# A change to a kernel

A Trainium2 kernel in Tile. Each change is traced through the code before it is run; then its result is given, and at the end why.

## The inputs

From the reference program:

~~~python
kernel_name = 'mk_gnn_ffn_d4_gnn_r8_32a928'
~~~

The reference program's inputs, by name, type and shape:

~~~text
x: float32 [256, 768]
src: int32 [4096]
dst: int32 [4096]
edge_type_3: int32 [4096]
L0_gnn_query_embs: float32 [8, 64, 768]
L0_gnn_W_rel1: float32 [3, 768, 768]
L0_gnn_W_root1: float32 [768, 768]
L0_gnn_b1: float32 [768]
L0_gnn_W_rel2: float32 [3, 768, 768]
L0_gnn_W_root2: float32 [768, 768]
L0_gnn_b2: float32 [768]
L0_gnn_Wg: float32 [768, 1536]
L0_gnn_bg: float32 [768]
L0_gnn_Wq: float32 [768, 1536]
L0_gnn_bq: float32 [768]
L0_ffn_g1: float32 [768]
L0_ffn_b1: float32 [768]
L0_ffn_g2: float32 [768]
L0_ffn_b2: float32 [768]
L0_ffn_Wr: float32 [768]
L0_ffn_br: float32 []
L0_ffn_Wq: float32 [768, 768]
L0_ffn_bq: float32 [768]
L0_ffn_Wk: float32 [768, 768]
L0_ffn_bk: float32 [768]
L0_ffn_Wv: float32 [768, 768]
L0_ffn_bv: float32 [768]
L0_ffn_Wo: float32 [768, 768]
L0_ffn_bo: float32 [768]
L0_ffn_Wm: float32 [768, 768]
L0_ffn_bm: float32 [768]
L0_ffn_W1: float32 [768, 384]
L0_ffn_bf1: float32 [384]
L0_ffn_W2: float32 [384, 768]
L0_ffn_bf2: float32 [768]
L1_gnn_W1: float32 [768, 1024]
L1_gnn_a_src1: float32 [4, 256]
L1_gnn_a_dst1: float32 [4, 256]
L1_gnn_b1: float32 [1024]
L1_gnn_g1: float32 [1024]
L1_gnn_be1: float32 [1024]
L1_gnn_Wr1: float32 [768, 1024]
L1_gnn_br1: float32 [1024]
L1_gnn_W2: float32 [1024, 768]
L1_gnn_a_src2: float32 [1, 768]
L1_gnn_a_dst2: float32 [1, 768]
L1_gnn_b2: float32 [768]
L1_gnn_g2: float32 [768]
L1_gnn_be2: float32 [768]
L1_gnn_Wr2: float32 [1024, 768]
L1_gnn_br2: float32 [768]
L1_ffn_Wr: float32 [8, 768]
L1_ffn_Wi: float32 [8, 384, 768]
L1_ffn_bi: float32 [8, 384]
L1_ffn_Wo: float32 [8, 768, 384]
L1_ffn_bo: float32 [8, 768]
L2_gnn_W1: float32 [1024, 768]
L2_gnn_att_src1: float32 [8, 128]
L2_gnn_att_dst1: float32 [8, 128]
L2_gnn_b1: float32 [1024]
L2_gnn_W2: float32 [768, 1024]
L2_gnn_att_src2: float32 [1, 768]
L2_gnn_att_dst2: float32 [1, 768]
L2_gnn_b2: float32 [768]
L2_ffn_gate_w: float32 [8, 768]
L2_ffn_gate_b: float32 [8]
L2_ffn_W1: float32 [8, 768, 768]
L2_ffn_B1: float32 [8, 768]
L2_ffn_W3: float32 [8, 768, 768]
L2_ffn_B3: float32 [8, 768]
L2_ffn_W2: float32 [8, 384, 768]
L2_ffn_B2: float32 [8, 768]
L2_ffn_Ws1: float32 [768, 768]
L2_ffn_Bs1: float32 [768]
L2_ffn_Ws3: float32 [768, 768]
L2_ffn_Bs3: float32 [768]
L2_ffn_Ws2: float32 [384, 768]
L2_ffn_Bs2: float32 [768]
L3_gnn_W: float32 [64, 64]
L3_gnn_attn_l: float32 [1, 12, 64]
L3_gnn_attn_r: float32 [1, 12, 64]
L3_gnn_W_res: float32 [64, 64]
L3_ffn_W_qkv: float32 [2304, 768]
L3_ffn_b_qkv: float32 [2304]
L3_ffn_W_gate: float32 [8, 768]
L3_ffn_b_gate: float32 [8]
L3_ffn_A: float32 [8, 16, 768]
L3_ffn_B_lora: float32 [8, 2304, 16]
L3_ffn_W_proj: float32 [768, 768]
L3_ffn_b_proj: float32 [768]
~~~

## The kernel

This version passes the check below. Parts that the changes do not touch are left out, as marked.

~~~python
from contextlib import ExitStack
import concourse.bass as bass
import concourse.tile as tile
from concourse import mybir
from concourse._compat import with_exitstack
from concourse.masks import make_identity
F32 = mybir.dt.float32
BF16 = mybir.dt.bfloat16
F16 = mybir.dt.float16
I32 = mybir.dt.int32
AF = mybir.ActivationFunctionType
OP = mybir.AluOpType
# ... lines 13 to 15 left out
P = 128
N = 256
NC = 2
D = 768
KD = D // P
NE = 4096
NREL = 3
NB, LQ = 8, 64
RING, PIECE = 8, 3 * D
# ... lines 25 to 35 left out
COL_AT = {}
# ... lines 37 to 41 left out
SMALL_AT = {}
# ... lines 43 to 47 left out
def graph_ffn_stack_kernel(ctx: ExitStack, tc: tile.TileContext, a: dict, out: bass.AP):
    nc = tc.nc
    const = ctx.enter_context(tc.tile_pool(name="const", bufs=1))
    small = ctx.enter_context(tc.tile_pool(name="small", bufs=2))
    wpool = ctx.enter_context(tc.tile_pool(name="weights", bufs=RING))
# ... lines 53 to 57 left out
    def bank(name="ps"):
        turn[0] += 1
        return one_bank(("al", "sd", "al", "qy")[turn[0] % 4], name)
# ... lines 61 to 64 left out
        return psacc.tile([P, 2, 512], F32, tag="acc", name=name)
    def st(shape, name, dtype=F32, bufs=2):
        return small.tile(shape, dtype, tag=name, name=name, bufs=bufs)
    def load_piece(pool, src, name, tag="w", bufs=None):
        kc, M = src.shape[0] // P, src.shape[1]
        t = pool.tile([P, PIECE], F32, tag=tag, name=name, bufs=bufs)[:, :kc * M].rearrange("p (c n) -> p c n", c=kc)
        nc.sync.dma_start(t, src.rearrange("(c p) n -> p c n", p=P))
        return t
# ... lines 73 to 77 left out
    pin = tc.keep_in_program_order
    def mm_t(ps, w, lo, xT, kcs, start=True, stop=True, fixed=False):
# ... lines 80 to 83 left out
    def mm_n(acc, w, xT, kcs, c, m, stop=True):
# ... lines 85 to 100 left out
    def col(name, i):
        at = COL_AT[name] + i
# ... lines 103 to 106 left out
    ident = const.tile([P, P], F32, name="ident")
# ... lines 108 to 136 left out
    def rank_mask(v, n, k, name):
# ... lines 138 to 140 left out
        own = v[:, :, :, None].to_broadcast([P, NC, n, n])
# ... lines 142 to 147 left out
        mask = st([P, NC, n], name)
        nc.vector.tensor_scalar(mask, rank, float(k), None, op0=OP.is_lt)
# ... lines 150 to 163 left out
        ps = bank("ps_router")
# ... lines 165 to 171 left out
    def attention(pool, qT, kT, v, ctxT):
# ... lines 173 to 192 left out
        def mix(hp, pr):
# ... lines 194 to 207 left out
        ahead = [weigh(0), weigh(1)]
# ... lines 209 to 218 left out
    def gat(pool, xl, H, C, a2, cnt, neg, clamp, post, by_pair, ready=None, spread=None, fill=None):
# ... lines 220 to 223 left out
        spreads, zs, rs, pts, tps, accs, due = {}, {}, {}, {}, {}, {}, []
# ... lines 225 to 268 left out
        def mix(h, d):
            if d not in accs:
                accs[d] = acc2("gat_acc")
            for lo in range(h * C, (h + w) * C, wide):
                i, at, j = lo // half, lo % half, lo // C - h
# ... lines 274 to 308 left out
    def scaled(dst, acc, r, C, H, hs, d, plus):
# ... lines 310 to 313 left out
        for h in hs:
            i, at, s = h * C // half, h * C % half, slice(h * C, (h + 1) * C)
# ... lines 316 to 327 left out
    held = ctx.enter_context(tc.tile_pool(name="keep", bufs=1, space=bass.MemoryType.DRAM))
    def bias_store(pool, name, n, w):
        at, m = COL_AT[name], w * 8 * n
        ps = bank("ps_b")
# ... lines 332 to 355 left out
    kept = held.tile([P, NC, N], F32, name="kept")
    dram = rel_ctx.enter_context(tc.tile_pool(name="dram", bufs=2, space=bass.MemoryType.DRAM))
    with tc.tile_pool(name="g0", bufs=1) as g0, tc.tile_pool(name="g0t", bufs=2) as g0t, \
            tc.tile_pool(name="g0s", bufs=3) as g0s, tc.tile_pool(name="g0w", bufs=5) as g0w:
# ... lines 360 to 364 left out
        xn = wtile("xn", (NC, D))
        hT = feature_tile("xT")
        ahead = [spread_of(x, D, c) for c in range(NC)]
# ... lines 368 to 387 left out
        pieces = [(r, c, i) for r in range(NREL) for c in range(NC) for i in range(2)]
        with tc.tile_pool(name="graph", bufs=1) as gp, tc.tile_pool(name="onehot", bufs=5) as oh:
# ... lines 390 to 401 left out
            accs = [acc2(f"cnt_acc{s}") for s in range(NC)]
            last = NE // P - 1
# ... lines 404 to 534 left out
        def blend(hT, qiT, nT, qy, c):
            cs = slice(c * P, (c + 1) * P)
            als = []
            def take():
                for i in range(2):
                    als.append(g0s.tile([P, 576], F32, tag="stg", name="al")[:, :384])
                    pin(nc.scalar.copy(als[i], al_ps[c][i]))
            first, gap = (3, 9) if c == 0 else (2, 1)
            later(1, take)
            for t in range(3):
                ks = slice(t * 2, t * 2 + 2)
                at = 256 if c == 0 or t != 1 else 0
# ... lines 547 to 561 left out
                def mix(th=th, old=old, new=new, sg=sg):
# ... lines 563 to 588 left out
        for layer in range(2):
# ... lines 590 to 593 left out
            gT = feature_tile("gT")
# ... lines 595 to 638 left out
            def total(b, f, g):
# ... lines 640 to 644 left out
            waiting, before = [], None
            for n, (b, f) in enumerate(units):
                q = qT[:, f, b * LQ:(b + 1) * LQ]
                if n % 3 == 2:
                    at = (n // 3) % 4 * LQ
# ... lines 650 to 652 left out
                if n % 3 != 2:
                    pin(nc.gpsimd.tensor_tensor(g, g, q[:, None, :].to_broadcast([P, NPB, LQ]), OP.mult))
                    waiting.append((b, f, g))
# ... lines 656 to 662 left out
                before = late[1]
# ... lines 664 to 667 left out
            hT, more = nT, []
            if layer == 0:
# ... lines 670 to 672 left out
                more = [(r, c, i) for c in range(NC) for r in range(NREL) for i in range(2)]
# ... lines 674 to 687 left out
    rows = ctx.enter_context(tc.tile_pool(name="rows", bufs=5))
    masks = ctx.enter_context(tc.tile_pool(name="masks", bufs=1))
# ... lines 690 to 692 left out
    cnt1 = masks.tile([P, NC, N], F32, name="cnt1")
# ... lines 694 to 703 left out
    with tc.tile_pool(name="f0", bufs=4) as f0, tc.tile_pool(name="f0t", bufs=5) as f0t, \
            tc.tile_pool(name="f0a", bufs=3) as f0a:
# ... lines 706 to 715 left out
        ahead = [spread_of(hs, D, c) for c in range(NC)]
# ... lines 717 to 719 left out
        before = f0a.tile([P, NC, N], F32, name="before", bufs=1)
# ... lines 721 to 724 left out
        ps = bank("ps_score")[:, :N]
# ... lines 726 to 728 left out
        at = SMALL_AT["L0_ffn_br"]
        nc.scalar.activation(sc, ps, AF.Sigmoid, bias=smalls[:, at:at + 1])
        own = f0a.tile([P, NC], F32, name="own", bufs=1)
        mask = f0a.tile([P, NC], F32, name="mask", bufs=1)
        keep = f0a.tile([P, NC], F32, name="keep", bufs=1)
        wcol = f0a.tile([P, NC], F32, name="wcol", bufs=1)
        for c in range(NC):
            t1 = f0a.tile([P, N], F32, name="t1", bufs=2)
            t2 = f0a.tile([P, N], F32, name="t2", bufs=2)
            nc.vector.tensor_tensor(t1[:, :P], sc[:, c * P:(c + 1) * P], ident, OP.mult)
            nc.vector.tensor_reduce(own[:, c:c + 1], t1[:, :P], AX.X, OP.add)
            nc.vector.tensor_scalar(t1, sc, own[:, c:c + 1], None, op0=OP.is_lt)
            nc.vector.scalar_tensor_tensor(t2, sc, own[:, c:c + 1], before[:, c, :], op0=OP.is_equal, op1=OP.mult)
            nc.vector.tensor_tensor(t1, t1, t2, OP.add)
            nc.vector.tensor_reduce(mask[:, c:c + 1], t1, AX.X, OP.add)
        top = float(max(1, int(round(0.15 * N))))
        nc.vector.tensor_scalar(keep, mask, top, None, op0=OP.is_ge)
        nc.vector.tensor_scalar(mask, mask, top, None, op0=OP.is_lt)
# ... lines 747 to 750 left out
        nc.vector.tensor_scalar(wcol, own, tot, None, op0=OP.mult)
        ps = bank("ps_pool")
# ... lines 753 to 759 left out
        for dst, wn in ((aT, "L0_ffn_Wq"), (kT, "L0_ffn_Wk")):
            w = load_w(a[wn], "w_qk")
            for o in range(KD):
                ps = bank("ps_qk")[:, :N]
                mm_t(ps, w, o * P, nT, KD)
                if dst is aT:
# ... lines 766 to 777 left out
        nc.vector.tensor_scalar(neg, cnt, 0.0, -BIG, op0=OP.is_equal, op1=OP.mult)
        nc.vector.tensor_copy(cnt1, cnt)
        for d in range(NC):
            nc.vector.tensor_tensor(cnt1[:, d, d * P:(d + 1) * P], cnt[:, d, d * P:(d + 1) * P], ident, OP.add)
        nc.vector.tensor_scalar(neg1, cnt1, 0.0, -BIG, op0=OP.is_equal, op1=OP.mult)
# ... lines 783 to 788 left out
        for c in range(NC):
# ... lines 790 to 792 left out
            nc.vector.tensor_scalar(ao[:, c, :], ao[:, c, :], mask[:, c:c + 1], None, op0=OP.mult)
# ... lines 794 to 798 left out
        accs = []
        for c in range(NC):
            accs.append(acc2("m_acc"))
            mm_n(accs[c], w, mT, KD, c, D)
        for c in range(NC):
            acc = accs[c]
# ... lines 805 to 811 left out
        for o in range(3):
            ps = bank("ps_f1")[:, :N]
# ... lines 814 to 820 left out
        xn = normed()
        for c in range(NC):
# ... lines 823 to 825 left out
            norm(x, xn, D, c)
    def plan(tiles):
        base, room, jump, more = [0] * 8, [0] * 8, [0] * 8, []
        for u, parts in enumerate(tiles):
            at = u * P
            for r, first, n in parts:
                if first == 0:
                    base[r] = at
                assert base[r] + first == at
                room[r] += n
                at += n
        for r in range(8):
            if room[r] < min(N, 2 * N // (r + 1)):
                jump[r] = (len(tiles) + len(more)) * P - room[r] - base[r]
                more.append(r)
        return base, room, jump, more
    def ranked(pool, mask):
        def tmp(shape, name, dtype=F32):
            return pool.tile(shape, dtype, name=name)
        ps = bank("ps_pos")
        for c in range(NC):
            for q in range(c + 1):
                pin(nc.tensor.matmul(ps[:, c * 8:(c + 1) * 8], upper if q == c else ones, mask[:, q, :],
                                     start=q == 0, stop=q == c))
        for q in range(NC):
            pin(nc.tensor.matmul(ps[:, 16:24], ones, mask[:, q, :], start=q == 0, stop=q == NC - 1))
        known = tmp([P, 24], "known")
        nc.vector.tensor_copy(known, ps[:, :24])
        total = known[:, 16:24]
        gt, eq = tmp([P, 8, 8], "rank_gt"), tmp([P, 8, 8], "rank_eq")
        other = total[:, None, :].to_broadcast([P, 8, 8])
        own = total[:, :, None].to_broadcast([P, 8, 8])
        nc.vector.tensor_tensor(gt, other, own, OP.is_gt)
        nc.vector.tensor_tensor(eq, other, own, OP.is_equal)
# ... lines 860 to 863 left out
        is_r = tmp([P, 8, 8], "is_r")
        nc.vector.scalar_tensor_tensor(is_r, rank[:, None, :].to_broadcast([P, 8, 8]), float(P),
                                       by_128[:, :, None].to_broadcast([P, 8, 8]), op0=OP.mult, op1=OP.is_equal)
        nc.vector.tensor_tensor(gt, is_r, by_128[:, None, :].to_broadcast([P, 8, 8]), OP.mult)
# ... lines 868 to 870 left out
        return known[:, :16].rearrange("p (c e) -> p c e", c=NC), total, is_r, who
    def dispatch(pool, plan_t, mask, before, total, is_r):
# ... lines 873 to 875 left out
        for i in range(3):
            nc.vector.tensor_tensor(q[:, i], is_r.rearrange("p r e -> p e r"),
                                    plan_t[:, i, None, :].to_broadcast([P, 8, 8]), OP.mult)
        of = tmp([P, 3, 8], "of_expert")
        nc.vector.tensor_reduce(of, q, AX.X, OP.add)
        full = tmp([P, 8], "over_e")
        nc.vector.tensor_tensor(full, total, of[:, 1], OP.is_gt)
        any_f = tmp([P, 1], "over_f")
        nc.vector.tensor_reduce(any_f, full, AX.X, OP.max)
        over = tmp([P, 1], "over", I32)
        nc.vector.tensor_copy(over, any_f)
        base, room, jump = (of[:, i, None, :].to_broadcast([P, NC, 8]) for i in range(3))
        v = tmp([P, NC, 8], "row_v")
        nc.vector.tensor_tensor(v, before, room, OP.is_ge)
        nc.vector.tensor_tensor(v, v, jump, OP.mult)
        nc.vector.tensor_tensor(v, v, base, OP.add)
        nc.vector.tensor_tensor(v, v, before, OP.add)
        lo, hi = tmp([P, NC, 8], "row_lo"), tmp([P, NC, 8], "row_hi")
        nc.vector.scalar_tensor_tensor(lo, mask, -8192.0, v, op0=OP.mult, op1=OP.add)
        nc.vector.scalar_tensor_tensor(hi, mask, 8192.0, v, op0=OP.mult, op1=OP.add)
        ends = tmp([P, NC, 2], "row_ends")
        nc.vector.tensor_reduce(ends[:, :, 0], lo, AX.X, OP.min)
        nc.vector.tensor_reduce(ends[:, :, 1], hi, AX.X, OP.max)
# ... lines 899 to 926 stand in the diff
            return rows, weights, mixT
        is_e = tmp([72, 8], "is_e", BF16)
        t = tmp([72, 8, 8], "is_e8")
        nc.vector.tensor_tensor(t, is_r[:72], sel[:, None, :].to_broadcast([72, 8, 8]), OP.mult)
        with nc.allow_low_precision("sums of one 1 and seven 0"):
            nc.vector.tensor_reduce(is_e, t, AX.X, OP.add)
        return places, is_e, over, rest
    def find(pool, places, first, n, name):
        hot = wide("hot").bitcast(BF16).rearrange("p (q m) -> p q m", q=4)[:, :, :n * P]
        for c in range(NC):
            for j in range(2):
                nc.vector.tensor_scalar(hot[:, c * 2 + j, :], count_up[:, :n * P], float(first), places[:, c, j:j + 1],
                                        op0=OP.add, op1=OP.is_equal)
        ps = bank("ps_slot")
        for u in range(n):
            for q in range(4):
                pin(nc.tensor.matmul(ps[:, u:u + 1], hot[:, q, u * P:(u + 1) * P], token[:, q // 2:q // 2 + 1],
                                     start=q == 0, stop=q == 3))
        slots = pool.tile([P, n], I32, name=name)
        nc.vector.tensor_copy(slots, ps[:, :n])
        return slots
    def down_t(acc, gT, w, c, cwT, b):
        for i in range(2):
            for k in range(3):
                pin(nc.tensor.matmul(acc[:, i, :384], gT[:, k, c * P:(c + 1) * P], w(k, i * 384, (i + 1) * 384),
# ... lines 952 to 954 left out
    def take_rows(dst, table, index):
        nc.gpsimd.indirect_dma_start(dst, None, table, bass.IndirectOffsetOnAxis(index, 0))
    def tile_t(pool, xg, name):
        t = pool.tile([P, KD, P], F32, name=name)
        for k in range(0, KD, 3):
            ps = bank("ps_xg")[:, :384].rearrange("p (k n) -> p k n", k=3)
            for j in range(3):
                pin(nc.tensor.transpose(ps[:, j, :], xg[:, (k + j) * P:(k + j + 1) * P], ident))
            nc.scalar.copy(t[:, k:k + 3, :], ps)
        return t
    def first_rows(pool, places, name):
        at = pool.tile([P, NC, P], F32, name="first_at")
        for c in range(NC):
            nc.vector.tensor_scalar(at[:, c, :], count_up[:, :P], places[:, c, 0:1], None, op0=OP.is_equal)
            nc.vector.scalar_tensor_tensor(at[:, c, :], count_up[:, :P], places[:, c, 1:2], at[:, c, :],
                                           op0=OP.is_equal, op1=OP.add)
        t = pool.tile([P, KD, P], F32, name=name)
        for k in range(0, KD, 3):
            ps = bank("ps_xg")[:, :384].rearrange("p (k n) -> p k n", k=3)
            for j in range(3):
                for c in range(NC):
                    pin(nc.tensor.matmul(ps[:, j, :], xn[:, c, (k + j) * P:(k + j + 1) * P], at[:, c, :],
                                         start=c == 0, stop=c == NC - 1))
            nc.scalar.copy(t[:, k:k + 3, :], ps)
        return t
    def by_parts(ps, parts, xT, k, ws, lo, hi, start, stop):
        at = 0
        for r, _, n in parts:
            pin(nc.tensor.matmul(ps[at:at + n, :], xT[:, k, at:at + n], ws[r](k, lo, hi), start=start, stop=stop))
            at += n
    def down_tile(gT, ws, parts, y):
        for i in range(2):
            ps = bank("ps_y")[:, :384]
            for k in range(3):
                by_parts(ps, parts, gT, k, ws, i * 384, (i + 1) * 384, k == 0, k == 2)
            nc.scalar.copy(y[:, i * 384:(i + 1) * 384], ps)
    def add_rows(gathered, ys, rows, weights):
        table = ys.rearrange("u p d -> (u p) d")
        for c in range(NC):
            for j in range(2):
# ... lines 995 to 1006 stand in the diff
    moe = ctx.enter_context(tc.tile_pool(name="moe", bufs=1))
    sel = moe.tile([72, 8], F32, name="sel")
    b13 = moe.tile([72, 2, D], BF16, name="b13_rows")
    bi = moe.tile([72, 1, 384], BF16, name="bi_rows")
    def pick(pool, is_e, parts):
        t = pool.tile([72, P], BF16, name="own")
        at = 0
        for r, _, n in parts:
            nc.vector.tensor_copy(t[:, at:at + n], is_e[:, r:r + 1].to_broadcast([72, n]))
            at += n
        return t
    def turned(pool, g):
        gT = pool.tile([P, 3, P], F32, name="g_turned")
        ps = bank("ps_g")[:, :384].rearrange("p (k n) -> p k n", k=3)
        for k in range(3):
            pin(nc.tensor.transpose(ps[:, k, :], g[:, k * P:(k + 1) * P], ident))
        nc.scalar.copy(gT, ps)
        return gT
    def finish(pool, to, gT, ws, parts):
        y = pool.tile([P, D], F32, tag="y", name="y")
        down_tile(gT, ws, parts, y)
        if to is not None:
            nc.scalar.dma_start(to, y)
        return y
    def nth(who, r):
        return nc.values_load(who[0:1, r:r + 1], [SP], min_val=0, max_val=7, **UNCHECKED)
# ... lines 1033 to 1040 stand in the diff
                    return
                loaded[key] = load()
                keys.append(key)
                at[0] += 1
        def done(*keys):
            freed.update(keys)
            pump()
        return loaded, pump, done
# ... lines 1049 to 1054 stand in the diff
    ones = moe.tile([P, P], F32, name="ones")
    count_up = moe.tile([P, 7 * P], F16, name="count_up")
    token = moe.tile([P, NC], BF16, name="token")
    by_128 = moe.tile([P, 8], F32, name="by_128")
    def constants(pool):
# ... lines 1060 to 1066 stand in the diff
                    if r == 0 or value != values[r - 1]:
                        nc.gpsimd.memset(plans[i][:, j, r:], float(value))
        nc.vector.memset(sel, 0.0)
        for g in range(3):
            r = slice(g * 32, g * 32 + 8)
            nc.vector.tensor_copy(sel[r], ident[r, g * 32:g * 32 + 8])
# ... lines 1073 to 1075 left out
        nc.vector.tensor_copy(count_up, up_i)
# ... lines 1077 to 1085 left out
    with tc.tile_pool(name="g1", bufs=1) as g1, tc.tile_pool(name="g1a", bufs=2) as g1a:
# ... lines 1087 to 1089 left out
        turn_chunk(xn, h0T, KD, 0)
        turn_chunk(xn, h0T, KD, 1)
# ... lines 1092 to 1099 left out
        for c in range(NC):
            acc = acc2("xl_acc")
            mm_n(acc, w, h0T, KD, c, hc)
            for i in range(2):
                nc.scalar.copy(xl[:, c, i * 512:(i + 1) * 512], acc[:, i, :])
# ... lines 1105 to 1109 left out
        def put(c, acc):
            nc.scalar.copy(halves(r1[:, c, :]), acc)
# ... lines 1112 to 1119 left out
        gat(g1a, xl, 4, 256, a2, cnt1, neg1, OP.add, post, False, fill=fill,
# ... lines 1121 to 1124 left out
        ahead = [spread_of(h1, hc, c) for c in range(NC)]
# ... lines 1126 to 1129 left out
        for c in range(NC):
            norm(h1, h1, hc, c, g_row, b_row, ahead[c])
            nc.vector.scalar_tensor_tensor(h1[:, c, :], h1[:, c, :], 0.0, r1[:, c, :], op0=OP.max, op1=OP.add)
        for c in range(NC):
# ... lines 1134 to 1136 left out
            nc.scalar.copy(halves(xl2[:, c, :]), acc[:, :, :384])
# ... lines 1138 to 1157 left out
        gat(g1a, xl2, 1, D, a2, cnt1, neg1, OP.add, post, False, fill=fill,
# ... lines 1159 to 1161 left out
        xn = normed()
        for c in range(NC):
            norm(x, xn, D, c)
    def add_acc(acc, c):
        nc.vector.tensor_tensor(halves(x[:, c, :]), acc[:, :, :384], halves(x[:, c, :]), OP.add)
    def weights_t(pool, cw, n, name):
        cwT = pool.tile([n, N], F32, name=name)
        nc.vector.memset(cwT, 1.0)
        ps = bank("ps_cw")
        for c in range(NC):
            nc.tensor.transpose(ps[:8, c * P:(c + 1) * P], cw[:, c, :], ident)
        nc.vector.tensor_copy(cwT[:8, :], ps[:8, :N])
        return cwT
    with tc.tile_pool(name="f1", bufs=1) as f1, tc.tile_pool(name="f1a", bufs=2) as f1a:
        table = held.tile([N, D], F32, name="table1")
        nc.gpsimd.dma_start(table.rearrange("(c p) d -> p c d", p=P), xn)
        xT = f1.tile([P, KD, N], F32, name="xT2")
        for c in range(NC):
            turn_chunk(xn, xT, KD, c)
        bo = f1.tile([8, D], F32, name="bo1")
        nc.gpsimd.dma_start(bo, a["L1_ffn_bo"])
# ... lines 1183 to 1195 stand in the diff
            return f1a.tile([P, D], F32, tag="rows", name=name, bufs=4)
        ys = results[0]
        def take(index):
            xg = gathered("xg")
            take_rows(xg, table, index)
            return xg
        def views(parts, kind):
            return {r: (lambda k, lo, hi, t=loaded[r, kind]: t[:, k, lo:hi]) for r, _, _ in parts}
        def up(xgT, parts, own):
            ps = acc2("up_acc")[:, 0, :384]
            pin(nc.tensor.matmul(ps, own, bi[:, 0, :], start=True, stop=False))
            ws = views(parts, "wi")
            for k in range(KD):
                by_parts(ps, parts, xgT, k, ws, 0, 384, False, k == KD - 1)
            g = f1a.tile([P, 384], F32, name="g1")
            nc.scalar.activation(g, ps, AF.Gelu)
            return g
        last_use = {}
        for u, parts in enumerate(TILES1):
            for r, _, _ in parts:
                last_use[r] = u
# ... lines 1217 to 1234 stand in the diff
        cwT = weights_t(f1, cw, 8, "cwT1")
        end = len(TILES1) - 1
        last = None
# ... lines 1238 to 1257 stand in the diff
            accs.append(acc2("moe_acc"))
# ... lines 1259 to 1265 stand in the diff
        xT = g2.tile([P, 8, N], F32, tag="t", name="xT3")[:, :KD, :]
        w = load_w(a["L2_gnn_W1T"], "w_g3")
        xl = g2.tile([P, NC, hc], F32, tag="l", name="xl3")
        asrc, adst, b1 = row("L2_gnn_att_src1"), row("L2_gnn_att_dst1"), row("L2_gnn_b1")
        a2 = st([P, 2, NC, 8], "gat_a8")
        for c in range(NC):
            turn_chunk(xn, xT, KD, c)
        for c in range(NC):
            acc = acc2("xl3_acc")
            mm_n(acc, w, xT, KD, c, hc)
            for i in range(2):
                nc.scalar.copy(xl[:, c, i * 512:(i + 1) * 512], acc[:, i, :])
# ... lines 1278 to 1294 left out
        for c in range(NC):
            acc = acc2("xl4_acc")
            mm_n(acc, w, h1T, 8, c, D)
            nc.scalar.copy(halves(xl2[:, c, :]), acc[:, :, :384])
            if c == 0:
                dots(g2a, a2, xl2, 0, 1, D, (asrc, adst), (0,))
        xn = normed()
        def post(d, hs, acc, rs):
            scaled(x, acc, rs, D, 1, hs, d, x[:, d, :])
            norm(x, xn, D, d)
        gat(g2a, xl2, 1, D, a2, cnt, neg, OP.add, post, False,
            ready=lambda h: dots(g2a, a2, xl2, 1, 1, D, (asrc, adst), (0,)))
    with tc.tile_pool(name="f2", bufs=1) as f2, tc.tile_pool(name="f2a", bufs=2) as f2a:
        table = held.tile([N, D], F32, name="table2")
        nc.gpsimd.dma_start(table.rearrange("(c p) d -> p c d", p=P), xn)
        xT = f2.tile([P, KD, N], F32, name="xT4")
        for c in range(NC):
            turn_chunk(xn, xT, KD, c)
        b2 = f2.tile([9, D], F32, name="b2")
        nc.gpsimd.dma_start(b2[0:8, :], a["L2_ffn_B2"])
        nc.gpsimd.dma_start(b2[8:9, :], a["L2_ffn_Bs2"].partition_broadcast(1))
        cw = router(xT, a["L2_ffn_gate_wT"])
        def up(o, w1, w3, xT, n, b1, b3, gT):
            p1, p3 = (bank(f"ps_e{i}")[:, :2 * n].rearrange("p (k n) -> p k n", k=2) for i in range(2))
# ... lines 1319 to 1321 left out
            h = f2a.tile([P, 2, 384], F32, tag="h2", name="hsw")[:, :, :n]
# ... lines 1323 to 1329 left out
            sgm = f2a.tile([P, 384], F32, tag="sgm2", name="sgm")[:, :n]
            nc.scalar.activation(sgm, h[:, 0, :], AF.Sigmoid, scale=1.702)
            nc.vector.scalar_tensor_tensor(gT[:, o, :], h[:, 1, :], 1.0, h[:, 0, :], op0=OP.add, op1=OP.mult)
            nc.vector.tensor_tensor(gT[:, o, :], gT[:, o, :], sgm, OP.mult)
        ws = [load_w(a[n], "w_s") for n in ("L2_ffn_Ws1", "L2_ffn_Ws3")]
        gs = f2.tile([P, 3, N], F32, name="gs")
        def up_shared(o):
            up(o, *ws, xT, N, lambda i: col("L2_ffn_Bs1", i), lambda i: col("L2_ffn_Bs3", i), gs)
        softmax8(cw)
        normalize8(cw)
        at = SMALL_AT["L2_ffn_gate_b"]
        s8 = st([P, NC, 8], "s8")
        nc.vector.tensor_tensor(s8, cw, smalls[:, None, at:at + 8].to_broadcast([P, NC, 8]), OP.add)
        sg = st([P, NC, 4], "sg")
        nc.vector.tensor_reduce(sg, s8.rearrange("p c (g j) -> p c g j", g=4), AX.X, OP.add)
        gm = rank_mask(sg, 4, 2, "mask4")
        gneg = st([P, NC, 4], "gneg")
        nc.vector.tensor_scalar(gneg, gm, 1.0, BIG, op0=OP.subtract, op1=OP.mult)
        s4 = s8.rearrange("p c (g j) -> p (c g) j", g=4)
        for t, op in ((gm, OP.mult), (gneg, OP.add)):
            nc.vector.tensor_tensor(s4, s4, t.rearrange("p c g -> p (c g)")[:, :, None].to_broadcast([P, NC * 4, 2]), op)
# ... lines 1351 to 1361 stand in the diff
            if kind == "2":
                return load_piece(f2a, src, "w_down", "down", DOWN)
            h = int(kind[1])
            src = src[h * 384:(h + 1) * 384, :]
            if ring is not None:
                return load_piece(f2a, src, "w_down", "down", DOWN)
            return load_piece(wpool, src, "w_e")
        DOWN, pieces = 3, []
        for parts in TILES2:
            for kind in ("10", "11", "30", "31", "2"):
                for r, first, _ in parts:
# ... lines 1373 to 1380 stand in the diff
        ys = results[1]
        def take(index):
            xg = gathered("xg")
            take_rows(xg, table, index)
            return xg
        last_use = {}
        for u, parts in enumerate(TILES2):
            for r, _, _ in parts:
                last_use[r] = u
        def free(u, kind):
            done(*[(r, kind) for r, _, _ in TILES2[u] if last_use[r] == u])
        def views(parts, kind):
            if kind == "2":
                return {r: (lambda k, lo, hi, t=loaded[r, kind]: t[:, k, lo:hi]) for r, _, _ in parts}
            return {r: (lambda k, lo, hi, r=r: loaded[r, f"{kind}{k // 3}"][:, k % 3, lo:hi]) for r, _, _ in parts}
        def up_tile(acc, xgT, parts, n, own, ks, u=None):
# ... lines 1397 to 1399 left out
            ws = views(parts, "13"[n])
            for k in ks:
                for i in range(2):
                    by_parts(acc[:, i, :384], parts, xgT, k, ws, i * 384, (i + 1) * 384, False, k == KD - 1)
                if k % 3 == 2 and u is not None:
                    free(u, f"{'13'[n]}{k // 3}")
        def gated(acc, h):
            nc.vector.tensor_tensor(h, acc[:, :, :384], h, OP.mult)
            nc.vector.tensor_scalar(h[:, 0, :], h[:, 0, :], 7.0, None, op0=OP.min)
            sgm = f2a.tile([P, 384], F32, tag="sgm2", name="sgm2")
            nc.scalar.activation(sgm, h[:, 0, :], AF.Sigmoid, scale=1.702)
            nc.vector.tensor_scalar(h[:, 1, :], h[:, 1, :], 7.0, -7.0, op0=OP.min, op1=OP.max)
            nc.vector.scalar_tensor_tensor(h[:, 1, :], h[:, 1, :], 1.0, h[:, 0, :], op0=OP.add, op1=OP.mult)
            nc.vector.tensor_tensor(sgm, h[:, 1, :], sgm, OP.mult)
            return sgm
        def first_factor(acc):
            h = f2a.tile([P, 2, 384], F32, tag="h2", name="h2")
# ... lines 1417 to 1423 stand in the diff
                parts = [(r, 0, P)]
                index[r] = nth(who, r)
                own = pick(f2a, is_e, parts)
                xgT = tile_t(f2a, take(slots[:, j:j + 1]), "xgT")
                for n in range(2):
                    acc = acc2("more_acc")
                    for h in range(2):
                        loaded[r, f"{'13'[n]}{h}"] = load(r, f"{'13'[n]}{h}", f2a)
                        up_tile(acc, xgT, parts, n, own, range(h * 3, h * 3 + 3))
                    if n == 0:
                        h2 = first_factor(acc)
# ... lines 1435 to 1455 stand in the diff
            if last is not None:
                gT = turned(f2a, last)
            if u < end:
                xgT = tile_t(f2a, xg, "xgT")
            acc = acc2("up3_acc")
            up_tile(acc, now, parts, 1, own, range(3), u)
            if last is not None:
                finish(f2a, ys[u - 1], gT, views(TILES2[u - 1], "2"), TILES2[u - 1])
                free(u - 1, "2")
            up_tile(acc, now, parts, 1, own, range(3, 6), u)
            last = gated(acc, h)
        add_rows(gathered, ys, rows2, w2s)
        ws2 = views([("s", 0, P)], "2")["s"]
        accs = []
        for c in range(NC):
            accs.append(acc2("moe2_acc"))
# ... lines 1472 to 1478 stand in the diff
        for i, n in enumerate(("L3_gnn_WT", "L3_gnn_WresT")):
            for j in range(2):
                nc.scalar.dma_start(bd[j * 64:(j + 1) * 64, i, j * 64:(j + 1) * 64], a[n])
        own = g3.tile([P, KD, 2, 2], F32, name="own3")
        nc.vector.memset(own, 0.0)
# ... lines 1484 to 1492 left out
        for c in range(NC):
            turn_chunk(xn, xT, KD, c)
        a2 = st([P, 2, NC, 12], "gat_a12")
        ps = bank("ps_a2")
# ... lines 1497 to 1505 left out
        pieces = [(i, c) for i in range(2) for c in range(NC)]
        def piece():
            i, c = pieces.pop(0)
# ... lines 1509 to 1512 left out
            pin(nc.scalar.copy(halves((ft, res)[i][:, c, :]), acc[:, :, :384]))
        def spread(h, w, ps):
# ... lines 1515 to 1517 left out
            for _ in range(2 if pieces else 0):
# ... lines 1519 to 1527 left out
        gat(g3a, ft, 12, 64, a2, cnt, neg, OP.max, post, True, spread=spread)
        xn = last_xn
    with tc.tile_pool(name="f3", bufs=1) as f3, tc.tile_pool(name="f3a", bufs=3) as f3a:
        xT = f3.tile([P, KD, N], F32, name="xT6")
        for c in range(NC):
            turn_chunk(xn, xT, KD, c)
# ... lines 1534 to 1536 left out
        cw = router(xT, a["L3_ffn_W_gateT"])
        at = SMALL_AT["L3_ffn_b_gate"]
        nc.vector.tensor_tensor(cw, cw, smalls[:, None, at:at + 8].to_broadcast([P, NC, 8]), OP.add)
        softmax8(cw)
        normalize8(cw)
        mask = rank_mask(cw, 8, 2, "mask8")
        nc.vector.scalar_tensor_tensor(cw.rearrange("p c e -> p (c e)"), cw.rearrange("p c e -> p (c e)"), 2.0,
                                       mask.rearrange("p c e -> p (c e)"), op0=OP.mult, op1=OP.mult)
        ad = f3.tile([P, NC, P], F32, name="ad")
        ps = bank("ps_ad").rearrange("p (c n) -> p c n", c=4)
# ... lines 1547 to 1549 left out
        for c in range(NC):
            nc.vector.tensor_tensor(ad[:, c, :].rearrange("p (e r) -> p e r", e=8),
                                    ps[:, c, :].rearrange("p (e r) -> p e r", e=8),
                                    cw[:, c, :, None].to_broadcast([P, 8, 16]), OP.mult)
        adT = f3.tile([P, N], F32, name="adT")
        ps = bank("ps_adT")[:, :N]
        for c in range(NC):
            nc.tensor.transpose(ps[:, c * P:(c + 1) * P], ad[:, c, :], ident)
        nc.scalar.copy(adT, ps)
        aT = f3.tile([P, KD, N], F32, name="aT6")
        kT = f3.tile([P, KD, N], F32, name="kT6")
        for i, dst in enumerate((aT, kT)):
            w = load_w(a["L3_ffn_W_qkvT"][:, i * D:(i + 1) * D], "w_qk3")
            for o in range(KD):
                ps = bank("ps_qk3")[:, :N]
# ... lines 1565 to 1593 left out
def _laid_out(inputs):
    import numpy as np
    i = {k: np.asarray(v) for k, v in inputs.items()}
    def split(w, axis):
        return np.concatenate([np.take(w, range(0, w.shape[axis], 2), axis), np.take(w, range(1, w.shape[axis], 2), axis)], axis)
    a = {}
    for n in ("x", "src", "dst", "edge_type_3", "L0_gnn_W_rel1", "L0_gnn_W_root1", "L0_gnn_W_rel2", "L0_gnn_W_root2",
# ... lines 1601 to 1604 left out
              "L2_ffn_W2", "L2_ffn_B2", "L2_ffn_Ws2", "L2_ffn_Bs2", "L3_ffn_b_proj"):
# ... lines 1606 to 1614 left out
    a["L1_ffn_WiT"] = i["L1_ffn_Wi"].transpose(0, 2, 1)
    a["L1_ffn_WoT"] = i["L1_ffn_Wo"].transpose(0, 2, 1)
# ... lines 1617 to 1630 left out
    as_col = dict(i)
# ... lines 1632 to 1637 left out
def kernel(**inputs):
# ... lines 1639 to 1642 left out
    for name, v in _laid_out(inputs).items():
        arrays[f"in_{name}"] = v
        args[name] = nc.dram_tensor(f"in_{name}", v.shape, mybir.dt.from_np(v.dtype), kind="ExternalInput").ap()
    out = nc.dram_tensor("out_0", (N, D), F32, kind="ExternalOutput").ap()
# ... lines 1647 to 1650 left out
~~~

## The check

Each version is built for the chip and then run in the instruction-level simulator with its race detector on. The run must end, and the outputs must be finite and agree with the reference within bounds. A version can fail by a data race, a semaphore race, a deadlock, NaN or inf, wrong values, a read of memory that it has not written, or a refusal by the build. The simulator fills memory that was never written with NaN and refuses most reads of bytes that still belong to an earlier tile. Tile gives a tile its slot at its first write; tiles of one tag take their slots in the order in which the code first writes them, while other ready work may be reordered; a deadlock over slots is found when the kernel is built.

## Change 1, to the kernel above

~~~diff
--- before.py
+++ after.py
@@ -899,28 +899,29 @@
         places = tmp([P, NC, 2], "places")
         nc.vector.tensor_scalar(places[:, :, 0], ends[:, :, 0], 8192.0, None, op0=OP.add)
         nc.vector.tensor_scalar(places[:, :, 1], ends[:, :, 1], -8192.0, None, op0=OP.add)
-        def rest(cw, last):
+        def rest(cw, first, n):
             weights = tmp([P, NC, 2], "row_w")
             for i, t in enumerate((lo, hi)):
                 nc.vector.tensor_tensor(t, t, ends[:, :, i, None].to_broadcast([P, NC, 8]), OP.is_equal)
                 nc.vector.tensor_tensor(t, t, cw, OP.mult)
                 nc.vector.tensor_reduce(weights[:, :, i], t, AX.X, OP.add)
             rel = tmp([P, NC, 2], "row_rel")
-            nc.vector.tensor_scalar(rel, places, float(last * P), None, op0=OP.subtract)
+            nc.vector.tensor_scalar(rel, places, float(first * P), None, op0=OP.subtract)
             mix = neg1.rearrange("p c (j n) -> p c j n", j=2)
-            for c in range(NC):
-                for j in range(2):
-                    nc.vector.tensor_scalar(mix[:, c, j, :], count_up[:, :P], rel[:, c, j:j + 1], weights[:, c, j:j + 1],
-                                            op0=OP.is_equal, op1=OP.mult)
-            nc.vector.tensor_tensor(mix[:, :, 0, :], mix[:, :, 0, :], mix[:, :, 1, :], OP.add)
-            ps = bank("ps_mix")[:, :N]
-            for c in range(NC):
-                nc.tensor.transpose(ps[:, c * P:(c + 1) * P], mix[:, c, 0, :], ident)
-            mixT = cnt1[:, 0, :]
-            nc.scalar.copy(mixT, ps)
+            mixT = [cnt1[:, u, :] for u in range(n)]
+            for u in range(n):
+                for c in range(NC):
+                    for j in range(2):
+                        nc.vector.tensor_scalar(mix[:, c, j, :], count_up[:, u * P:(u + 1) * P], rel[:, c, j:j + 1],
+                                                weights[:, c, j:j + 1], op0=OP.is_equal, op1=OP.mult)
+                nc.vector.tensor_tensor(mix[:, :, 0, :], mix[:, :, 0, :], mix[:, :, 1, :], OP.add)
+                ps = bank("ps_mix")[:, :N]
+                for c in range(NC):
+                    nc.tensor.transpose(ps[:, c * P:(c + 1) * P], mix[:, c, 0, :], ident)
+                nc.scalar.copy(mixT[u], ps)
             kept = tmp([P, NC, 2], "row_kept")
             nc.vector.tensor_scalar(kept, rel, 0.0, None, op0=OP.is_lt)
-            nc.vector.scalar_tensor_tensor(kept, rel, float(P), kept, op0=OP.is_ge, op1=OP.add)
+            nc.vector.scalar_tensor_tensor(kept, rel, float(n * P), kept, op0=OP.is_ge, op1=OP.add)
             nc.vector.tensor_tensor(weights, weights, kept, OP.mult)
             rows = tmp([P, NC, 2], "rows", I32)
             nc.vector.tensor_tensor(rows, places, kept, OP.mult)
@@ -995,12 +996,14 @@
                 y = gathered("yg")
                 take_rows(y, table, rows[:, c, j:j + 1])
                 nc.vector.scalar_tensor_tensor(x[:, c, :], y, weights[:, c, j:j + 1], x[:, c, :], op0=OP.mult, op1=OP.add)
+    def mix_in(acc, y, mixT, c, stop=False):
+        for i in range(2):
+            pin(nc.tensor.matmul(acc[:, i, :384], mixT[:, c * P:(c + 1) * P], y[:, i * 384:(i + 1) * 384],
+                                 start=False, stop=stop))
     def end_tiles(accs, y, mixT):
         xn = normed()
         for c in range(NC):
-            for i in range(2):
-                pin(nc.tensor.matmul(accs[c][:, i, :384], mixT[:, c * P:(c + 1) * P], y[:, i * 384:(i + 1) * 384],
-                                     start=False, stop=True))
+            mix_in(accs[c], y, mixT, c, True)
             add_acc(accs[c], c)
             norm(x, xn, D, c)
         return xn
@@ -1033,8 +1036,8 @@
     def stream(pieces, held_by_others):
         loaded, freed, rings, at = {}, set(), {"w": [None] * (RING - len(held_by_others)) + held_by_others}, [0]
         freed.add(None)
-        def pump():
-            while at[0] < len(pieces):
+        def pump(upto=None):
+            while at[0] < len(pieces if upto is None else pieces[:upto]):
                 key, ring, bufs, load = pieces[at[0]]
                 keys = rings.setdefault(ring, [])
                 if len(keys) >= bufs and keys[len(keys) - bufs] not in freed:
@@ -1049,6 +1052,7 @@
     TILES1 = [[(0, 0, 128)], [(0, 128, 64), (7, 0, 64)], *[[(r, 0, 128)] for r in range(1, 5)], [(5, 0, 64), (6, 0, 64)]]
     TILES2 = [[(0, 0, 128)], [(0, 128, 64), (7, 0, 64)], [(1, 0, 128)], [(3, 0, 64), (4, 0, 64)], [(2, 0, 128)],
               [(5, 0, 64), (6, 0, 64)]]
+    MIXED = (2, 1)
     plans = [moe.tile([P, 3, 8], F32, name=f"plan{i}") for i in range(2)]
     results = [held.tile([len(t) + len(plan(t)[3]), P, D], F32, name=f"ys{i}") for i, t in enumerate((TILES1, TILES2))]
     upper = moe.tile([P, P], F32, name="upper")
@@ -1060,7 +1064,7 @@
         zero = pool.tile([P, D], F32, name="zero")
         nc.gpsimd.memset(zero, 0.0)
         for i, tiles in enumerate((TILES1, TILES2)):
-            more = results[i][len(tiles) - 1:]
+            more = results[i][len(tiles) - MIXED[i]:]
             nc.gpsimd.dma_start(more.rearrange("u p d -> p u d"), zero[:, None, :].to_broadcast([P, more.shape[0], D]))
             for j, values in enumerate(plan(tiles)[:3]):
                 for r, value in enumerate(values):
@@ -1183,13 +1187,14 @@
         cw = router(xT, a["L1_ffn_WrT"])
         mask = rank_mask(cw, 8, 2, "mask8")
         before, total, is_r, who = ranked(f1, mask)
-        def load(r, kind):
+        def load(r, kind, pool=wpool, *ring):
             if kind == "wi":
                 index[r] = nth(who, r)
-            return load_piece(wpool, a["L1_ffn_WiT" if kind == "wi" else "L1_ffn_WoT"][index[r]], kind)
+            return load_piece(pool, a["L1_ffn_WiT" if kind == "wi" else "L1_ffn_WoT"][index[r]], kind, *ring)
         index = {}
         loaded, pump, done = stream([((r, kind), "w", RING, lambda r=r, kind=kind: load(r, kind)) for parts in TILES1
                                      for kind in ("wi", "wo") for r, first, _ in parts if first == 0], [])
+        pump(4)
         places, is_e, over, rest = dispatch(f1, plans[0], mask, before, total, is_r)
         more = plan(TILES1)[3]
         def gathered(name):
@@ -1217,18 +1222,20 @@
         def free(u, kind):
             done(*[(r, kind) for r, _, _ in TILES1[u] if last_use[r] == u])
         xgT = first_rows(f1, places, "first_xgT")
+        slots1 = find(f1, places, P, len(TILES1) - 1, "slots1")
         count = nc.values_load(over[0:1, 0:1], min_val=0, max_val=1, **UNCHECKED)
+        ahead = dict(loaded)
         with tc.If(count > 0, preferred_fallthrough_block=False):
             slots = find(f1, places, len(TILES1) * P, len(more), "slots1_more")
             for j, r in enumerate(more):
                 parts = [(r, 0, P)]
                 for kind in ("wi", "wo"):
-                    loaded[r, kind] = load(r, kind)
+                    loaded[r, kind] = load(r, kind, f1a, "more", 2)
                 g = up(tile_t(f1a, take(slots[:, j:j + 1]), "xgT"), parts, pick(f1a, is_e, parts))
                 finish(f1a, ys[len(TILES1) + j], turned(f1a, g), views(parts, "wo"), parts)
             index.clear()
+        loaded.update(ahead)
         pump()
-        slots = find(f1, places, P, len(TILES1) - 1, "slots1")
         softmax8(cw)
         nc.vector.tensor_tensor(cw, cw, mask, OP.mult)
         normalize8(cw)
@@ -1238,20 +1245,21 @@
         for u, parts in enumerate(TILES1):
             now = xgT
             if u < end:
-                xg = take(slots[:, u:u + 1])
+                xg = take(slots1[:, u:u + 1])
             if u == 0:
-                rows1, w1s, mixT = rest(cw, end)
+                rows1, w1s, mixT = rest(cw, end - 1, 2)
             g = up(now, parts, pick(f1a, is_e, parts))
             free(u, "wi")
+            if u == end:
+                add_rows(gathered, ys, rows1, w1s)
             if last is not None:
                 gT = turned(f1a, last)
             if u < end:
                 xgT = tile_t(f1a, xg, "xgT")
             if last is not None:
-                finish(f1a, ys[u - 1], gT, views(TILES1[u - 1], "wo"), TILES1[u - 1])
+                y = finish(f1a, ys[u - 1] if u < end else None, gT, views(TILES1[u - 1], "wo"), TILES1[u - 1])
                 free(u - 1, "wo")
             last = g
-        add_rows(gathered, ys, rows1, w1s)
         gT = turned(f1a, last)
         accs = []
         for c in range(NC):
@@ -1259,7 +1267,9 @@
             for i in range(2):
                 pin(nc.tensor.matmul(accs[c][:, i, :384], cwT[:, c * P:(c + 1) * P], bo[:, i * 384:(i + 1) * 384],
                                      start=True, stop=False))
-        xn = end_tiles(accs, finish(f1a, None, gT, views(parts, "wo"), parts), mixT)
+        for c in range(NC):
+            mix_in(accs[c], y, mixT[0], c)
+        xn = end_tiles(accs, finish(f1a, None, gT, views(parts, "wo"), parts), mixT[1])
     with tc.tile_pool(name="g2", bufs=1) as g2, tc.tile_pool(name="g2a", bufs=2) as g2a:
         hc = 1024
         split = bias_load(g2, b13, stored["L2_ffn_B1"], 6, 2)
@@ -1351,11 +1361,10 @@
         mask = rank_mask(s8, 8, 2, "mask8")
         up_shared(0)
         before, total, is_r, who = ranked(f2, mask)
-        places, is_e, over, rest = dispatch(f2, plans[1], mask, before, total, is_r)
         index = {}
         def load(r, kind, ring=None):
             if r == "s":
-                return load_piece(f2a, a["L2_ffn_Ws2"], "w_down", "down", DOWN)
+                return load_piece(wpool, a["L2_ffn_Ws2"], "w_s2")
             if r not in index:
                 index[r] = nth(who, r)
             src = a[f"L2_ffn_W{kind[0]}"][index[r]]
@@ -1373,8 +1382,10 @@
                     if first == 0:
                         pieces.append(((r, kind), *(("d", DOWN) if kind == "2" else ("w", RING)),
                                        lambda r=r, kind=kind: load(r, kind)))
-        pieces.append((("s", "2"), "d", DOWN, lambda: load("s", "2")))
+        pieces.append((("s", "2"), "w", RING, lambda: load("s", "2")))
         loaded, pump, done = stream(pieces, ["s0", "s1", "s2", "s3"])
+        pump(4)
+        places, is_e, over, rest = dispatch(f2, plans[1], mask, before, total, is_r)
         more = plan(TILES2)[3]
         def gathered(name):
             return f2a.tile([P, D], F32, tag="rows", name=name, bufs=4)
@@ -1417,7 +1428,9 @@
             nc.scalar.copy(h, acc[:, :, :384])
             return h
         up_shared(1)
+        slots2 = find(f2, places, 0, len(TILES2), "slots2")
         count = nc.values_load(over[0:1, 0:1], min_val=0, max_val=1, **UNCHECKED)
+        ahead = dict(loaded)
         with tc.If(count > 0, preferred_fallthrough_block=False):
             slots = find(f2, places, len(TILES2) * P, len(more), "slots2_more")
             for j, r in enumerate(more):
@@ -1435,21 +1448,21 @@
                 loaded[r, "2"] = load(r, "2")
                 finish(f2a, ys[len(TILES2) + j], turned(f2a, gated(acc, h2)), views(parts, "2"), parts)
             index.clear()
+        loaded.update(ahead)
         pump()
-        slots = find(f2, places, 0, len(TILES2), "slots2")
-        xg = take(slots[:, 0:1])
+        xg = take(slots2[:, 0:1])
         nc.vector.tensor_tensor(cw, cw, mask, OP.mult)
         up_shared(2)
         done("s0", "s1", "s2", "s3")
         end = len(TILES2) - 1
-        rows2, w2s, mixT = rest(cw, end)
+        rows2, w2s, mixT = rest(cw, end, 1)
         cwT = weights_t(f2, cw, 9, "cwT2")
         xgT = tile_t(f2a, xg, "xgT")
         last = None
         for u, parts in enumerate(TILES2):
             own, now = pick(f2a, is_e, parts), xgT
             if u < end:
-                xg = take(slots[:, u + 1:u + 2])
+                xg = take(slots2[:, u + 1:u + 2])
             acc = acc2("up1_acc")
             up_tile(acc, now, parts, 0, own, range(6), u)
             h = first_factor(acc)
@@ -1472,7 +1485,7 @@
             down_t(accs[c], gs, ws2, c, cwT, b2)
             if c == 0:
                 gT = turned(f2a, last)
-        xn = end_tiles(accs, finish(f2a, None, gT, views(parts, "2"), parts), mixT)
+        xn = end_tiles(accs, finish(f2a, None, gT, views(parts, "2"), parts), mixT[0])
     with tc.tile_pool(name="g3", bufs=1) as g3, tc.tile_pool(name="g3a", bufs=2) as g3a:
         bd = g3.tile([P, 2, P], F32, name="bd")
         nc.vector.memset(bd, 0.0)
~~~

### Trace

1. Hunks in order.
 - `rest(cw, first, n)`: builds n transposed mix tiles in `cnt1[:, u, :]`, with scratch in `neg1`; one PSUM bank per u; the kept bound becomes `n * P`.
 - `mix_in`: accumulating matmuls split out of `end_tiles`.
 - `pump(upto)`: bounded prefetch.
 - `MIXED = (2, 1)`: zero fill of `results[i][len(tiles) - MIXED[i]:]`.
 - f1: `load` gains pool and ring, `pump(4)` precedes `dispatch`, `slots1` is found before the If, `ahead` saves and restores `loaded`, the If uses tag "more" with 2 bufs in f1a.
 - f1 tile loop: `rest(cw, end - 1, 2)`, `add_rows` at `u == end`, tile 5's y stays in SBUF.
 - f2: `Ws2` goes to the wpool ring, `pump(4)` before `dispatch`, `slots2` before the If, `ahead`, `mixT[0]`.

2. `rest` shapes. `cnt1` is `[P, NC, N]` with NC = 2, so `cnt1[:, u, :]` for u = 0, 1 is [128, 256], the shape of `ps[:, :N]`. `count_up` has 7 * P columns, so u = 1 reads 128..255, in range. Its values reach at most 895, and the comparison stays exact in F16. `rel` and `weights` are both F32, so the two pointer scalars share a dtype, as the Trainium skill requires of a VectorE instruction. Is `cnt1[:, 1, :]` still wanted? Its printed readers are the two g1 `gat` calls; g2 and g3 pass `cnt` and `neg`. It is dead by f1.

3. `neg1` reuse over u. Trip u = 0 writes `mix[:, c, j, :]`, adds j = 1 into j = 0 and transposes j = 0. Trip u = 1 rewrites all four blocks before its own add. The rewrite follows the transposes' reads in traced order, and Tile records that dependency. No stale sum survives.

4. Numbers in f1. TILES1 has 7 tiles and end = 6, so `first = 5`. `rel = places - 640`. Tile 5 gives rel 0..127 and matches u = 0; tile 6 gives 128..255 and matches u = 1. `kept` is rel < 0 or rel >= 256, covering tiles 0..4 and the overflow tiles. The mix reads `weights` before `weights * kept` overwrites it. Every routed row is counted exactly once. In f2, first = 5 and n = 1 reproduce the old numbers.

5. Who writes the DRAM rows that `add_rows` gathers? At u = 1..5, `finish` stores ys[0]..ys[4]. At u = 6 `add_rows` is traced after all five stores, and `finish` then gets `None`. Rows not kept become row 0, which is written. ys[5] is never stored, but `results[0][5:]` is zero-filled, as are the overflow tiles when the If is not taken. `more.shape[0]` follows the longer slice. No unwritten row is read.

6. `gathered` has 4 slots. At u = 6 there is no `take`, and tile 6's xg was taken and turned at u = 5. `add_rows` needs four rows at once at most, each consumed by one VectorE operation. This closes without a slot cycle.

7. Lifetime of `y`. Tag "y" is in f1a with 2 bufs. The u = 6 `finish` writes tile 5's y, read by both `mix_in` calls; the last `finish` takes the other slot, freed when ys[4]'s store ends. `views(TILES1[5], "wo")` is built before `free(5, "wo")`. At the end `parts` is TILES1[6], so `mixT[1]` pairs with tile 6 and `mixT[0]` with tile 5.

8. PSUM groups. Each `accs[c][:, i]` is 512 F32 wide, a full 2 KiB bank. The `cwT` matmul carries start=True, `mix_in` for tile 5 has start=False and stop=False, and the final one stops. No other group lies in those banks, and the matmuls are pinned in order. The Trainium skill says that a matmul without first_mm adds where the written bit is set, and the start matmul set all 384 columns over 128 partitions. The sum is complete before `add_acc`.

9. f1 prefetch. The first pieces are (0,wi), (0,wo), (7,wi), (7,wo). `keys` starts as eight None, so four loads pass. `who`, from `ranked`, precedes `pump(4)`. All four index uses finish within the pump. `index.clear()` then loses only 0 and 7, whose pieces are loaded; the next piece, (1,wi), sets index[1] afresh. Could the If's `loaded[0, "wi"]` leak into tile 0? `loaded.update(ahead)` restores the prefetched tiles, and later pumps overwrite the rest.

10. Slots inside the If. The old path took wpool slots; four of those are now held across the branch. The new loads use "more" with 2 bufs: wi and wo of one expert, both last read in that trip by `up` and `finish`. The next trip waits only on readers already traced. No cycle forms.

11. Space for "more": PIECE * 4 = 9216 bytes, so 18432 extra.
 - f1a: rows 12288, more 18432, g1 3072, xgT 6144, own 512, g_turned 3072, y 6144 = 49664.
 - f2a, unchanged in size: rows 12288, down 27648, h2 6144, sgm2 3072, xgT 6144, own 512, g_turned 3072, y 6144 = 65024.
 - f1's own large tiles: xT2 6144, bo 3072, cwT 1024, first_at 1024, first_xgT 3072 = 14336. f2's: 6144 + 3072 + 3072 + 1024 = 13312.
 The `ranked` and `dispatch` temporaries are shared in kind. f1 stays about 14 KB under f2, which sits on the same outer pools and already fits.

12. f2 prefetch. `keys` is four None plus s0..s3, so (0,10), (0,11), (0,30), (0,31) all pass. `ws` holds the other four wpool slots. After the If, (0,"2") finds index empty and `r not in index` reloads it. The If's pieces use f2a "down" because `ring` is f2a or the kind is "2"; none of those slots is held across the branch now. `DOWN` and `load` are defined before `pump(4)`. `places`, from the moved `dispatch`, first appears in the later `find`.

13. Can `("s","2")` starve in the w ring? There are 32 expert w pieces, so its position is 8 + 32 = 40 and it needs keys[32], w piece 24, which is (5,"10"). That is freed at u = 5, n = 0, k = 2. Earlier pieces must have passed: (5,"2") needs (3,"2") and (6,"2") needs (4,"2"), both freed at u = 4 after tile 3's `finish`; (6,"31") needs (2,"31"), freed at the end of u = 4. So the u = 5 pump reaches `s` and loads it before `ws2 = views(...)`. `Ws2`, through the same `load_piece`, still fills one piece. The slot is that of (5,"10"), whose readers are already traced. It closes.

14. Moved `find` calls. `places`, `count_up` and `token` exist beforehand; "slots1" and "slots2" are separate from the "_more" names, so the branch's tiles do not wait for their slots. `hot` is consumed within `find`. Its pool and the body of `one_bank` are left out, but each call holds its bank only locally. The extra `bank` call shifts the rotation, and two consecutive calls never share a tag (al, sd, al, qy).

15. Weighing. No fault was met. The riskiest new access is tile 5's output kept only in SBUF while `add_rows` reads the table: `kept` with `float(n * P)` and the zero fill from `MIXED` close it. The next riskiest is the prefetch across the If, closed by `loaded.update(ahead)`. The remaining doubt lies in the left-out allocator lines. The forecast is a pass.

Verdict before the run: it passes the check (chance of passing: 88 in 100).

### Result

The version passed the check. It also gave the right result on a Trainium2 chip.

## Why change 1 passed

A near version deadlocked:

~~~text
DeadlockException: Deadlock detected!
Tile wi_4566 (needed by I-4567, InstDMACopy from kernel.py::71) is waiting for a slot of tag 'more' of pool 'f1a' (bufs=2); all of that tag's slots are held by wi_4514, wo_4516.
Tile own_4741 (needed by I-4742, InstTensorCopy from kernel.py::1018) is waiting for a slot of tag 'own' (without tag= or offset=, a tile's tag is its name) of pool 'f1a' (bufs=2); all of that tag's slots are held by own_4637, own_4689.
If the tiles on a line above must be live at the same time, raise bufs= for their tag or give some of them another tag.
  line 1656, in kernel: with tile.TileContext(nc) as tc:
~~~

From that version to this one:

~~~diff
--- before.py
+++ after.py
@@ -1225,4 +1225,5 @@
         slots1 = find(f1, places, P, len(TILES1) - 1, "slots1")
         count = nc.values_load(over[0:1, 0:1], min_val=0, max_val=1, **UNCHECKED)
+        ahead = dict(loaded)
         with tc.If(count > 0, preferred_fallthrough_block=False):
             slots = find(f1, places, len(TILES1) * P, len(more), "slots1_more")
@@ -1234,4 +1235,5 @@
                 finish(f1a, ys[len(TILES1) + j], turned(f1a, g), views(parts, "wo"), parts)
             index.clear()
+        loaded.update(ahead)
         pump()
         softmax8(cw)
@@ -1429,4 +1431,5 @@
         slots2 = find(f2, places, 0, len(TILES2), "slots2")
         count = nc.values_load(over[0:1, 0:1], min_val=0, max_val=1, **UNCHECKED)
+        ahead = dict(loaded)
         with tc.If(count > 0, preferred_fallthrough_block=False):
             slots = find(f2, places, len(TILES2) * P, len(more), "slots2_more")
@@ -1446,4 +1449,5 @@
                 finish(f2a, ys[len(TILES2) + j], turned(f2a, gated(acc, h2)), views(parts, "2"), parts)
             index.clear()
+        loaded.update(ahead)
         pump()
         xg = take(slots2[:, 0:1])
~~~

The easiest break was the f1 overflow branch. `pump(4)` puts experts 0 and 7 into `loaded`, and the later `pump()` does not load those keys again. The branch loop then runs `loaded[r, kind] = load(r, kind, f1a, "more", 2)` for `more`, which by `plan` is [0, 1, 2, 5, 6].

Without a restore, tiles 0 and 1 would read expert 0's weights through the branch's "more" tiles. Those reads come after the If, so the tiles stay live, while "more" has two slots and each trip takes both, wi and wo.

The message agrees: `wi_4566` waits for tag 'more', held by `wi_4514, wo_4516`. Only expert 0's pair has readers after the If, since later pumps replace experts 1, 2, 5 and 6 before they are read, so it is that pair which blocks the second trip. The `own_4741` line is likely downstream: its trip cannot get a slot while earlier trips are stuck. The rule, a tile keeping its slot until its last reader, is Tile's and shows in the message.

`ahead = dict(loaded)` and `loaded.update(ahead)` put the prefetched tiles back, so each "more" tile is last read within its trip. Experts 1, 2, 5 and 6 are loaded afresh by later pumps. The f2 pair does the same for (0,"10") to (0,"31"); the near version lacked it too, but the message does not name f2, and no run lacking only that pair is shown.

The trace in hindsight. Step 9 decided it, quoting `loaded.update(ahead)`, but it saw a leak into tile 0, not a held slot. Step 10's "last read in that trip" is true only because of that line, which it did not cite. Step 15 ranked tile 5's output first; the near run shows that leaving out the restore is a proven break.

Step 2 is false in "Its printed readers are the two g1 `gat` calls": `nc.vector.tensor_scalar(neg1, cnt1, 0.0, -BIG, ...)` reads it too, earlier. Step 9 is false in "loses only 0 and 7": the branch also set 1, 2, 5 and 6, so six entries go.

The pass settles the space and bank doubts of steps 11 and 14 for this build. Steps 2 and 14 leaned on left-out lines for `count_up`'s values and the bank helpers.

To carry over. When a prefetch is moved ahead of a branch that writes the same dictionary keys, check which tile each key names after the branch: a branch tile read later keeps its slot and can starve the branch's next trip.
